# A change to a kernel

A Trainium2 kernel in raw Bass. Each change is traced through the code before it is run; then its result is given, and at the end why.

## The inputs

From the reference program:

~~~python
kernel_name = 'mk_recurrent_d1_jaxref_r4_a6d66e'
_drawn_inputs = setup_inputs
def setup_inputs(seed: int=0):
    np.random.seed(seed)
    _w = jnp.asarray
    def _L0_attn_setup():
        import jax, jax.numpy as jnp
        import numpy as np
        THETA = 10000.0
        def _rope_tables(seq_len, dk, dtype):
            pos = jnp.arange(seq_len, dtype=jnp.float32)[:, None]
            k = jnp.arange(dk // 2, dtype=jnp.float32)[None, :]
            angle = pos / THETA ** (2.0 * k / dk)
            return (jnp.sin(angle).astype(dtype), jnp.cos(angle).astype(dtype))
        def _apply_rope(t, sin, cos):
            even = t[..., 0::2]
            odd = t[..., 1::2]
            even_out = even * cos - odd * sin
            odd_out = even * sin + odd * cos
            out = jnp.stack([even_out, odd_out], axis=-1)
            return out.reshape(t.shape)
        key = jax.random.key(seed)
        ks = jax.random.split(key, 5)
        b, s, d = (2, 512, 256)
        std = np.sqrt(2.0 / (d + d))
        return {'x': jax.random.normal(ks[0], (b, s, d), dtype=jnp.float32), 'wq': jax.random.normal(ks[1], (d, d), dtype=jnp.float32) * std, 'wk': jax.random.normal(ks[2], (d, d), dtype=jnp.float32) * std, 'wv': jax.random.normal(ks[3], (d, d), dtype=jnp.float32) * std, 'wo': jax.random.normal(ks[4], (d, d), dtype=jnp.float32) * std}
    _L0_attn_in = _L0_attn_setup()
    def _L0_ffn_setup():
        import jax, jax.numpy as jnp
        import numpy as np
        DIM = 256
        HIDDEN = 768
        SCALE = 1.0 / 127.0
        def _dequant(w_int, dtype):
            return w_int.astype(dtype) * jnp.asarray(SCALE, dtype)
        key = jax.random.key(seed)
        k_x, k_g, k_u, k_d = jax.random.split(key, 4)
        x = jax.random.normal(k_x, (4, 512, DIM), dtype=jnp.float32)
        w_gate = jax.random.randint(k_g, (HIDDEN, DIM), -127, 128, dtype=jnp.int32)
        w_up = jax.random.randint(k_u, (HIDDEN, DIM), -127, 128, dtype=jnp.int32)
        w_down = jax.random.randint(k_d, (DIM, HIDDEN), -127, 128, dtype=jnp.int32)
        return {'x': x, 'w_gate': w_gate, 'w_up': w_up, 'w_down': w_down}
    _L0_ffn_in = _L0_ffn_setup()
    _d = {'L0_attn_x': _L0_attn_in['x'], 'L0_attn_wq': _L0_attn_in['wq'], 'L0_attn_wk': _L0_attn_in['wk'], 'L0_attn_wv': _L0_attn_in['wv'], 'L0_attn_wo': _L0_attn_in['wo'], 'L0_ffn_w_gate': _L0_ffn_in['w_gate'], 'L0_ffn_w_up': _L0_ffn_in['w_up'], 'L0_ffn_w_down': _L0_ffn_in['w_down']}
    _x0 = _d['L0_attn_x']
    _d['L0_attn_x'] = jax.random.normal(jax.random.fold_in(jax.random.key(seed), 1), (8, 1024, 256), dtype=_x0.dtype)
    del _x0
    return _d
def setup_inputs(seed=0):
    import zlib
    import numpy as np
    out = dict(_drawn_inputs(seed))
    spreads = {}
    factors = {}
    for name, (base, spread) in spreads.items():
        noise = np.random.default_rng([zlib.crc32(name.encode()), seed]).standard_normal(out[name].shape)
        drawn = base * np.exp(spread * noise) if base else spread * noise
        out[name] = jnp.asarray(drawn.astype(out[name].dtype))
    for name, factor in factors.items():
        out[name] = (out[name] * factor).astype(out[name].dtype)
    return out
~~~

## The kernel

This version passes the check below. Parts that the changes do not touch are left out, as marked.

~~~python
import concourse.bass as bass
from concourse import mybir
from contextlib import ExitStack
F32 = mybir.dt.float32
F16 = mybir.dt.float16
BF16 = mybir.dt.bfloat16
I32 = mybir.dt.int32
ACT = mybir.ActivationFunctionType
ALU = mybir.AluOpType
AX = mybir.AxisListType
P = 128
B, S, D = 8, 1024, 256
H, DK = 16, 16
# ... lines 14 to 17 left out
KD = D // P
MH = HID // P
CH = 512
CT = CH // P
HALVES = S // CH
PAIRS = DK // 2
GH = 4
NG = H // GH
QB = S // P
# ... lines 27 to 33 left out
SLOTS = 3
# ... lines 35 to 42 left out
        self.sem = ctx.enter_context(nc.semaphore(name))
# ... lines 44 to 47 left out
    def after(self, step, count=None):
# ... lines 49 to 51 left out
def wait(eng, stage, step, count=None):
    eng.wait_ge(stage.sem, stage.after(step, count))
def hold(eng, sem):
    eng.sem_inc(sem, 1)
def earlier(step, n):
    return step[0], step[1] - n
class Chain:
    def __init__(self, eng, sem):
        self.eng, self.sem, self.n = eng, sem, 0
# ... lines 61 to 64 left out
def project_phase(nc, ps, keep, x, wq, wk, wv, wo, w_gate, w_up, w_down, cs, scratch):
    q_parts_d, k_parts_d, v_d, gate_d = scratch
    ident, identh, woT, gs, g_st = keep["ident"], keep["identh"], keep["woT"], keep["gs"], keep["g_st"]
    pick, future, exp_table, s_c = keep["pick"], keep["future"], keep["exp_table"], keep["s_c"]
    ctx = ExitStack()
    with ctx:
        sb = lambda n, s, d: ctx.enter_context(nc.sbuf_tensor(n, s, d))
        sem = lambda n: ctx.enter_context(nc.semaphore(n))
# ... lines 73 to 106 left out
        t_pe, t_hi, t_lo = stage("t_pe", 1), stage("t_hi", 1), stage("t_lo", 1)
# ... lines 108 to 140 left out
        def normalise(dve, step):
            c = step[1] % HALVES
            wait(dve, x_hi, earlier(step, 1))
            wait(dve, x_lo, earlier(step, 1))
            wait(dve, ln_rs, step)
            for a in range(CT):
                ins = dve.tensor_scalar(xn[:, a], xs[:, c, a], mv[:, a, 0:1], rstd[:, a:a + 1],
                                        ALU.subtract, ALU.mult)
            ins.then_inc(ln_xn.sem, 1)
# ... lines 150 to 256 left out
                ch(dve.tensor_tensor(keep["oscale"][:, :], winv[:, 2:3], winv[:, 3:4], ALU.mult))
# ... lines 258 to 320 left out
        with nc.Block() as block:
# ... lines 322 to 358 left out
            def low_part(eng, step, i):
                wait(eng, rot_add, step, i + 1)
                wait(eng, part_hi, step, i + 1)
                eng.tensor_tensor(parts[i][step[1]][:, 1], rr[i][:, :, :], parts[i][step[1]][:, 0],
                                  ALU.subtract).then_inc(part_lo[i].sem, 1)
            def low(eng, step, m):
                if m in (0, LOW_POOL):
                    wait(eng, down_pe, earlier(step, 1))
                wait(eng, hid_hi, step, m + 1)
                eng.tensor_tensor(hl[:, m], h32[:, m % NH], hh[:, m], ALU.subtract).then_inc((lo_pool if m < LOW_POOL else lo_dve).sem, 1)
# ... lines 369 to 371 left out
            def _(dve):
                for s in (t_lo, rot_mul, hid, part_lo[0], lo_dve):
                    s.start(dve)
                def take_low(step):
                    wait(dve, t_pe, step)
                    dve.tensor_copy(xTl.rearrange("p k s -> p (k s)")[:, :], ps[:, T0 + 1, :].bitcast(F16)).then_inc(t_lo.sem, 1)
                dve.wait_ge(s_const, 16)
                def rotate(step, i, pe_stage):
                    c = step[1]
                    wait(dve, rot_add, earlier(step, 1), i + 1)
# ... lines 382 to 386 left out
                def hidden(step, m):
# ... lines 388 to 391 left out
                    dve.scalar_tensor_tensor(out=h32[:, m % NH], in0=ps[:, FFN[m] + 1, :], scalar=QSCALE * HSCALE,
                                             in1=sg[:, m % NH], op0=ALU.mult, op1=ALU.mult).then_inc(hid.sem, 1)
# ... lines 394 to 413 left out
            def _(pool):
# ... lines 415 to 432 left out
                def rotated(step, i):
                    wait(pool, part_hi, earlier(step, 1), i + 1)
                    wait(pool, part_lo[i], earlier(step, 1))
                    wait(pool, rot_mul, step, i + 1)
                    pool.tensor_tensor(rr[i][:, :, :], tq[i][:, :, 0, :], tq[i][:, :, 1, :], ALU.add).then_inc(rot_add.sem, 1)
# ... lines 438 to 450 left out
            def _(act):
                for s in (t_hi, part_hi, v_act, silu, hid_hi, gate_act):
                    s.start(act)
                def take_high(step):
                    wait(act, t_pe, step)
                    act.activation(xTh.rearrange("p k s -> p (k s)")[:, :], ps[:, T0, :].bitcast(F16), ACT.Copy).then_inc(t_hi.sem, 1)
                def high_part(step, i):
                    wait(act, qk_st, earlier(step, 2))
                    wait(act, rot_add, step, i + 1)
                    act.activation(parts[i][step[1]][:, 0], rr[i][:, :, :], ACT.Copy).then_inc(part_hi.sem, 1)
                def values(step):
                    wait(act, v_st, earlier(step, 1))
                    wait(act, v_pe, step)
                    act.activation(vs[:, :, :, 0:DK].rearrange("p a h v -> p (a h) v"),
                                   ps[:, V0:V0 + 2, :].rearrange("p c (h v) -> p (c h) v", v=DK),
                                   ACT.Copy).then_inc(v_act.sem, 1)
                def gate(step, m):
# ... lines 468 to 470 left out
                    act.activation(sg[:, m % NH], ps[:, FFN[m], :], ACT.Silu, scale=QSCALE).then_inc(silu.sem, 1)
                def high(step, m):
                    if m == 0:
                        wait(act, down_pe, earlier(step, 1))
                    wait(act, hid, step, m + 1)
                    act.activation(hh[:, m], h32[:, m % NH], ACT.Copy).then_inc(hid_hi.sem, 1)
                take_high((0, 0))
                def chunk(step, more):
# ... lines 479 to 498 left out
                    wait(act, g_st, earlier(step, 2))
                    for j in range(2):
                        wait(act, down_pe, step, j + 1)
                        act.activation(gs[:, step[1], 2 * j:2 * j + 2].rearrange("p a d -> p (a d)"), ps[:, V0 + j, :],
                                       ACT.Silu, scale=QSCALE / HSCALE).then_inc(gate_act.sem, 1)
                over_batches(act, chunk)
            @block.tensor
            def _(pe):
                for s in (q_pe, k_pe, v_pe, gu_pe, down_pe):
                    s.start(pe)
                def transposes(step):
                    wait(pe, t_lo, earlier(step, 1))
                    wait(pe, t_hi, earlier(step, 1))
# ... lines 512 to 520 left out
                def chunk(step, more):
                    wait(pe, t_hi, step)
                    wait(pe, t_lo, step)
                    products = ((xTh, 0), (xTl, 0), (xTh, 1))
                    terms = [(kd, xx, wp) for kd in range(KD) for xx, wp in products]
                    for i, done in enumerate((q_pe, k_pe)):
                        wait(pe, hid, earlier(step, 1), (MH, MH - 1)[i])
# ... lines 528 to 532 left out
                    wait(pe, gate_act, earlier(step, 1))
# ... lines 534 to 577 left out
def key_units():
    units = []
    for c in range(S // CH):
        for kb in range((c + 1) * CT):
            lo = max(kb * P, c * CH)
# ... lines 583 to 592 left out
    for qb, lo, slot in ((1, 0, 0), (5, CH, 1), (6, CH, 1), (2, 0, 0)):
        units.append((slot, [(j, qb, lo, 2 * P) for j in range(PAIR)]))
    for (q0, lo0), (q1, lo1), slot in (((0, 0), (4, CH), 1), ((2, 2 * P), (6, 6 * P), 2)):
        units.append((slot, [(j, q, lo, P) for j in range(PAIR) for q, lo in ((q0, lo0), (q1, lo1))]))
# ... lines 597 to 607 left out
def attention_phase(nc, ps, keep, x, scratch, out):
    q_parts_d, k_parts_d, v_d, gate_d = scratch
    ident, identh, woT, escale, oscale = (keep[n] for n in ("ident", "identh", "woT", "escale", "oscale"))
    pick, future, exp_table, s_c = keep["pick"], keep["future"], keep["exp_table"], keep["s_c"]
    MAXU, EXPU = query_units(), key_units()
# ... lines 613 to 618 stand in the diff
    ctx = ExitStack()
    with ctx:
        sb = lambda n, s, d: ctx.enter_context(nc.sbuf_tensor(n, s, d))
        sem = lambda n: ctx.enter_context(nc.semaphore(n))
        stage = lambda n, k: Stage(ctx, nc, n, k, NG)
        for g in range(1, NG):
# ... lines 625 to 629 left out
        mxp = [sb(f"mxp{i}", [P, GH, QB, SLOTS_Q], F32) for i in range(2)]
        mxa = [sb(f"mxa{i}", [P, GH * QB], F32) for i in range(2)]
        mneg = sb("mneg", [GH * QB, P], F32)
        mp = sb("mp", [GH * QB, MAXROWS, P], F16)
# ... lines 634 to 648 stand in the diff
        mx_join, mx_t, mx_neg, mx_parts = stage("mx_join", 1), stage("mx_t", 1), stage("mx_neg", 1), stage("mx_parts", MAXROWS)
        mx_ld = stage("mx_ld", 16 * 2 * MAXROWS)
        st_pe, expo, causal = stage("st_pe", NU), stage("expo", NU), stage("causal", ND)
        pv_pe, o_act, o_pe = stage("pv_pe", NSTEP), stage("o_act", 2), stage("o_pe", 2)
        o_rec, o_norm = stage("o_rec", 2), stage("o_norm", 2)
        o_ld = [sem(f"o_ld{c}") for c in range(HALVES)]
        t_hi, t_lo, t_tr, t_ev, t_wo, t_out, t_mul, t_add = (Stage(ctx, nc, n, 1, QB) for n in (
            "ta_hi", "ta_lo", "t_tr", "t_ev", "t_wo", "t_out", "t_mul", "t_add"))
        o_st = [Stage(ctx, nc, f"o_st{c}", 16, 1) for c in range(HALVES)]
# ... lines 658 to 661 left out
        x_v, gate_v, out_v = halves(x), halves(gate_d), halves(out)
        def nth(step, n):
            b, g = step
            d = (g + n) // NG
            return (b + d if d else b), (g + n) % NG
        def ahead(step, n):
            b, g = step
            return not isinstance(b, int) or b * NG + g + n < B * NG
# ... lines 670 to 677 left out
        def slot_of(turn):
            return 2 * (turn % SLOTS)
        ORDER = "EMEMEMEMEMEMEMEMEMEMEEMEEMEEMEMEMEMEM-M"
        E_TURN, M_TURN = ([t for t, kind in enumerate(ORDER) if kind == k] for k in "EM")
        TURNS = len(ORDER)
        assert TURNS % SLOTS == 0 and len(E_TURN) == NU and len(M_TURN) == NM
        def wait_slot(pe, step, turn):
            while True:
                turn -= SLOTS
                if turn < 0 and step == (0, 0):
                    ms, u = first_maxima[turn]
                    wait(pe, max_dve, ms, u + 1)
                    return
                if turn < 0:
                    step, turn = nth(step, -1), turn + TURNS
                if ORDER[turn] == "E":
                    wait(pe, expo, step, E_TURN.index(turn) + 1)
                    return
                todo = maxima_of(step)
                if ORDER[turn] == "M" and M_TURN.index(turn) < len(todo):
                    ms, u = todo[M_TURN.index(turn)]
# ... lines 699 to 714 stand in the diff
                return (CT if c else 0) + kb if c else kb
            last_of = {}
            for u in range(NU):
                last_of[key_step(u)] = u
            V_AT = (9, 13, 15, 15, 20, 23, 26, 34, 37, TURNS + 1, TURNS + 3, TURNS + 7)
            late = [s for s in range(NSTEP) if V_AT[s] >= TURNS]
            TAKE1, OUT1, NORM1 = 3, 17, 9
            TAKE0, OUT0, NORM0 = 8, 23, 10
# ... lines 723 to 728 stand in the diff
            def _(sp):
                mx_ld.start(sp)
                for s in o_st:
# ... lines 732 to 736 left out
                def load_max(step):
                    g = step[1]
                    wait(sp, st_pe, earlier(step, NG))
# ... lines 740 to 751 left out
                def load_output(b, c):
                    if isinstance(b, int) and b == 0 and c == 0:
                        wait(sp, g_st, (B - 1, HALVES - 1))
                    wait(sp, t_add, (b - 1, (c + 1) * CT - 1))
                    sp.dma_start(gt[:, c], gate_v[b, c]).then_inc(o_ld[c], 16)
                    sp.dma_start(xt[:, c], x_v[b, c]).then_inc(o_ld[c], 16)
                def store_output(b, c):
                    wait(sp, t_add, (b, (c + 1) * CT - 1))
                    sp.dma_start(out_v[b, c], zt[:, c]).then_inc(o_st[c].sem, 16)
                def group(step, prev):
                    b, g = step
                    if ahead(step, 3):
                        wait(sp, st_pe, earlier(step, 1))
                        load_stacks(sp, keep, parts_d, nth(step, 3))
                    if prev:
                        if ahead(step, 1):
                            wait(sp, pv_pe, nth(step, -1))
                            load_v(nth(step, 1))
                    before = output_tiles((b, 1))[0]
                    if g == 1 and before:
                        load_output(b - 1, 1)
                    if g == NG - 1:
                        if before:
                            store_output(b - 1, 0)
                        load_output(b, 0)
                    if ahead(step, 1):
# ... lines 778 to 790 stand in the diff
                    s.start(pool)
                for g in range(1, NG):
                    ins = pool.memset(ks[g][:, :, :], MAX_UNIT)
                ins.then_inc(s_cl, 1)
                def split_max(step):
                    wait(pool, mx_ld, earlier(step, 1))
                    wait(pool, mx_neg, step)
                    hold(pool, s_held)
                    pool.tensor_scalar(mp[:, 0], mneg[:, :], 1.0, 0.0, ALU.mult, ALU.add).then_inc(mx_parts.sem, 1)
                    wait(pool, mx_parts, step, 1)
                    pool.tensor_tensor(mp[:, 1], mneg[:, :], mp[:, 0], ALU.subtract).then_inc(mx_parts.sem, 1)
                def mask(step, n):
                    kb, lo, w, hs = EXPU[diag_units[n]]
                    s = key_step(diag_units[n])
                    blk = pr[s % PROBS].rearrange("p (t j) s -> p t j s", t=2)[:, :, hs[0]:hs[-1] + 1, 0:P]
                    wait(pool, expo, step, diag_units[n] + 1)
                    hold(pool, s_held)
                    pool.affine_select(out=blk, in_=blk, compare_op=ALU.is_ge, fill=0.0, base=0,
                                       pattern=[[0, 2], [0, len(hs)], [1, P]], channel_multiplier=-1).then_inc(causal.sem, 1)
                def split_tile(tile):
# ... lines 811 to 830 stand in the diff
                    for u in range(NU):
                        if u == SPLIT_AT and ahead(step, 1):
                            split_max(nth(step, 1))
                        if u in diag_units:
                            mask(step, diag_units.index(u))
                        for i in range(2):
                            if u == HALVE[i] and tiles[i]:
# ... lines 838 to 849 stand in the diff
                par, n = step[1] % 2, 2 * len(pieces)
                per = GH * QB // n
                if u == 0:
                    wait(dve, mx_join, earlier(step, 2))
# ... lines 854 to 856 left out
                dve.tensor_reduce(dst, ps[:, slot:slot + 2, :].rearrange("p t (n s) -> p (t n) s", s=w),
                                  axis=AX.X, op=ALU.max).then_inc(max_dve.sem, 1)
            def join_max(dve, step):
                par = step[1] % 2
                wait(dve, mx_t, earlier(step, 2))
                wait(dve, max_dve, step)
                dve.tensor_reduce(mxa[par][:, :], mxp[par].rearrange("p h q s -> p (h q) s"), axis=AX.X,
                                  op=ALU.max).then_inc(mx_join.sem, 1)
            def negate_max(dve, step):
                wait(dve, mx_parts, earlier(step, 1))
                wait(dve, mx_t, step)
                dve.tensor_scalar(mneg[:, :], ps[0:GH * QB, M0, 0:P], -1.0 / MAX_UNIT, None, ALU.mult).then_inc(mx_neg.sem, 1)
            @block.vector
            def _(dve):
# ... lines 871 to 876 left out
                def normalise(step, c):
                    o = ps[:, M0, :].rearrange("p (r v) -> p r v", v=VW)
                    b, g = step
                    if g == 0 and b > 1:
                        wait(dve, t_lo, (b - 2, (c + 1) * CT - 1))
                    wait(dve, o_norm, earlier(step, 1), c + 1)
                    wait(dve, o_pe, step, c + 1)
                    dve.reciprocal(rec[:, c], o[:, :, DK]).then_inc(o_rec.sem, 1)
                    wait(dve, o_rec, step, c + 1)
                    dve.tensor_tensor(an[b % 2][:, c * CT:(c + 1) * CT, g * GH * DK:(g + 1) * GH * DK].rearrange("p q (h e) -> p q h e", e=DK),
                                      o[:, :, 0:DK].rearrange("p (q h) e -> p q h e", h=GH),
                                      rec[:, c].rearrange("p (q h) -> p q h", h=GH).unsqueeze(3).to_broadcast([P, CT, GH, DK]),
                                      ALU.mult).then_inc(o_norm.sem, 1)
# ... lines 890 to 894 left out
                def group(step, prev):
                    todo = maxima_of(step)
                    for n in range(NU):
                        if n < len(todo):
                            ms, u = todo[n]
                            maximum(dve, ms, u, slot_of(M_TURN[n]))
                            if u == NM - 1:
                                join_max(dve, ms)
                        if n == NORM1 and prev:
                            normalise(nth(step, -1), 1)
                        if n == NORM0:
# ... lines 906 to 913 stand in the diff
                    s.start(act)
                act.wait_ge(s_c, 10)
                act.activation(exp_table[:, :], exp_table[:, :], ACT.Exp).then_inc(s_held, 1)
                exp_scale = act.alloc_register("exp_scale")
                act.load(exp_scale, escale[0:1, 0:1].bitcast(I32))
                out_scale = act.alloc_register("out_scale")
                act.load(out_scale, oscale[0:1, 0:1].bitcast(I32))
                def exponentials(step, u):
                    kb, lo, w, hs = EXPU[u]
                    s = key_step(u)
# ... lines 924 to 930 stand in the diff
                def take_output(step, c):
                    wait(act, o_pe, earlier(step, 1), c + 1)
# ... lines 933 to 946 stand in the diff
                        exponentials(step, u)
                        for i in range(2):
                            if u == EV[i] and tiles[i]:
                                take_tile(tiles[i], M0)
                            if u == MUL[i] and tiles[i]:
                                take_product(tiles[i], M0)
                        if u == TAKE1 and prev:
# ... lines 954 to 964 stand in the diff
                    s.start(pe)
                pe.wait_ge(s_c, 9)
                def queries_by_keys(step, u, slot):
# ... lines 968 to 979 left out
                    if any(masked):
                        for half in range(2):
                            for t in range(2):
                                r = slice(t * TILE, (t + 1) * TILE)
                                o = ps[:, slot + t, :].rearrange("p (n s) -> p n s", s=w)[:, :, w - P + half * TILE:w]
                                ins = pe.matmul(o, pick[r, half ^ t, :], future[r, half ^ t, 0:len(pieces), half * TILE:P],
                                                start=False, stop=half == 1, skip_group_check=True)
# ... lines 987 to 996 stand in the diff
                            r = slice(t * TILE, t * TILE + ROWS)
                            ins = pe.matmul(ps[:, slot + t, n * w:(n + 1) * w], ks[g][r, j, kb * P:(kb + 1) * P],
                                            qs[g][r, j, lo:lo + w], start=n == 0, stop=True, skip_group_check=True)
                    ins.then_inc(st_pe.sem, 1)
                def times_v(step, s):
                    b, g = step
                    c = 0 if s < CT else 1
                    kb = s if s < CT else s - CT
                    lo = max(kb * P - c * CH, 0)
                    if s == 0:
                        pe.wait_ge(v_ld[g % 2], b * 32 + 16 * (g // 2) + 16)
                    if kb == 0:
                        wait(pe, o_act, *((step, 1) if c else (earlier(step, 1), 2)))
                    nd = [n for n, u in enumerate(diag_units) if key_step(u) == s]
                    if nd:
                        wait(pe, causal, step, nd[-1] + 1)
                    wait(pe, expo, step, last_of[s] + 1)
                    for j in range(GH):
                        ins = pe.matmul(ps[VW * j:VW * (j + 1), O0, lo:CH], vt[g % 2][:, kb, j, :],
                                        pr[s % PROBS][:, j, 0:CH - lo], start=kb == 0, stop=kb == (c + 1) * CT - 1)
                    ins.then_inc(pv_pe.sem, 1)
                def transpose_max(step):
                    wait(pe, o_norm, earlier(step, 1), 1)
                    wait(pe, mx_join, step)
                    pe.matmul(ps[0:GH * QB, M0, 0:P], mxa[step[1] % 2][:, :], ident[:, :],
                              start=True, stop=True).then_inc(mx_t.sem, 1)
                def transpose_output(step, c, tile=None):
                    if c == 0:
# ... lines 1025 to 1031 stand in the diff
                    for a in range(CT):
                        ins = pe.transpose(ps[:, M0, a * P:(a + 1) * P], ot[:, c, a * P:(a + 1) * P], ident[:, :])
                    ins.then_inc(o_pe.sem, 1)
                def transpose_tile(tile, bank):
                    wait(pe, t_lo, tile)
                    for lo in range(2):
# ... lines 1038 to 1050 stand in the diff
                    if n >= SLOTS:
                        wait(pe, max_dve, first_maxima[n - SLOTS][0], first_maxima[n - SLOTS][1] + 1)
                    queries_by_keys(ms, u, slot_of(n - len(first_maxima)))
                    if (ms, u) == ((0, 0), NM - 1):
                        transpose_max((0, 0))
                pe.wait_ge(s_cl, 1)
                def group(step, prev):
                    todo = maxima_of(step)
                    tiles = output_tiles(step)
                    for n in range(TURNS):
                        if ORDER[n] == "E":
                            keys_by_queries(step, E_TURN.index(n))
                        if ORDER[n] == "M" and M_TURN.index(n) < len(todo):
                            wait_slot(pe, step, n)
                            queries_by_keys(*todo[M_TURN.index(n)], slot_of(n))
                        for s in range(NSTEP):
                            if V_AT[s] == n:
                                times_v(step, s)
                            if prev and V_AT[s] == n + TURNS:
                                times_v(nth(step, -1), s)
                        if n == TR[0] and tiles[0]:
                            wait(pe, t_out, earlier(tiles[0], 1))
                            transpose_tile(tiles[0], M0)
                        if n == TR[1] and tiles[1]:
                            if ahead(step, 1):
                                wait(pe, mx_neg, nth(step, 1))
                            else:
                                wait(pe, o_norm, step, 1)
                            transpose_tile(tiles[1], M0)
                        for i in range(2):
                            if n == WO[i] and tiles[i]:
                                project_tile(tiles[i], M0)
                        if n == OUT1 and prev:
                            transpose_output(nth(step, -1), 1, tiles[0])
                        if n == OUT0:
# ... lines 1086 to 1105 stand in the diff
    k_parts_d = nc.dram_tensor("k_parts_d", [B, PARTS * 2 * P, S], F16).ap()
    v_d = nc.dram_tensor("v_d", [B, QB, P, H * VW], F32).ap()
    gate_d = nc.dram_tensor("gate_d", [B, S, D], F32).ap()
    with ExitStack() as ctx:
        ps = ctx.enter_context(nc.psum_tensor("ps", [P, 8, 512], F32))
        keep = {"ident": ctx.enter_context(nc.sbuf_tensor("ident", [P, P], F32)),
                "identh": ctx.enter_context(nc.sbuf_tensor("identh", [P, P], F16)),
                "woT": ctx.enter_context(nc.sbuf_tensor("woT", [P, 2, KD, D], F16)),
                "oscale": ctx.enter_context(nc.sbuf_tensor("oscale", [P, 1], F32)),
                "pick": ctx.enter_context(nc.sbuf_tensor("pick", [P, 2, P], BF16)),
                "future": ctx.enter_context(nc.sbuf_tensor("future", [P, 2, 4, P], BF16)),
                "exp_table": ctx.enter_context(nc.sbuf_tensor("exp_table", [1, 1], F32)),
                "s_c": ctx.enter_context(nc.semaphore("s_c")),
                "escale": ctx.enter_context(nc.sbuf_tensor("escale", [P, 1], F32)),
                "gs": ctx.enter_context(nc.sbuf_tensor("gs", [P, HALVES, CT, D], F32)),
                "qs": [ctx.enter_context(nc.sbuf_tensor("qs0", [P, PAIR, S], F16))],
                "ks": [ctx.enter_context(nc.sbuf_tensor("ks0", [P, PAIR, S], F16))],
                "qk_ld": [ctx.enter_context(nc.semaphore(f"qk_ld{g}")) for g in range(NG)],
# ... lines 1124 to 1148 left out
~~~

## The check

Each version is built for the chip and then run in the instruction-level simulator with its race detector on. The run must end, and the outputs must be finite and agree with the reference within bounds. A version can fail by a data race, a semaphore race, a deadlock, NaN or inf, wrong values, a read of memory that it has not written, or a refusal by the build. The simulator fills memory that was never written with NaN and refuses most reads of bytes that still belong to an earlier tile.

## Change 1, to the kernel above

~~~diff
--- before.py
+++ after.py
@@ -613,6 +613,7 @@
     NM, NU = len(MAXU), len(EXPU)
     SHIFT = 8
     PROBS = 4
+    TILES = 4
     NSTEP = sum((c + 1) * CT for c in range(S // CH))
     diag_units = [u for u, (kb, lo, w, hs) in enumerate(EXPU) if lo == kb * P]
     ND = len(diag_units)
@@ -634,15 +635,17 @@
         ot = sb("ot", [P, 2, CH], F32)
         rec = sb("rec", [P, 2, CT * GH], F32)
         an = [sb(f"an{i}", [P, QB, D], F32) for i in range(2)]
-        ah = sb("ah", [P, 2, 2, D], F16)
+        ah = sb("ah", [P, TILES, 2, D], F16)
         gt = sb("gt", [P, HALVES, CT, D], F32)
         xt = sb("xt", [P, HALVES, CT, D], F32)
         zt = sb("zt", [P, HALVES, CT, D], F32)
-        ws = sb("ws", [P, 2, D], F32)
-        yt = sb("yt", [P, 2, D], F32)
-        aT = sb("aT", [P, 2, 2, KD, P], F16)
+        ws = sb("ws", [P, TILES, D], F32)
+        yt = sb("yt", [P, TILES, D], F32)
+        aT = sb("aT", [P, TILES, 2, KD, P], F16)
         s_held = sem("s_held2")
         s_cl = sem("s_cl")
+        s_end = [sem(f"s_end{i}") for i in range(2)]
+        s_stored = sem("s_stored")
         s_unfilled = sem("s_unfilled")
         v_ld = [sem(f"v_ld{g}") for g in range(2)]
         max_pe, max_dve = stage("max_pe", NM), stage("max_dve", NM)
@@ -699,16 +702,24 @@
                     wait(pe, max_dve, ms, u + 1)
                     return
         with nc.Block() as block:
-            def over_groups(group):
+            LAST = B - 1, NG - 1
+            def over_groups(group, last_group):
                 for b in range(B):
                     for g in range(NG):
-                        group((b, g), (b, g) != (0, 0))
+                        if (b, g) == LAST:
+                            last_group(LAST, nth(LAST, -1))
+                        else:
+                            group((b, g), (b, g) != (0, 0))
             def output_tiles(step):
                 b, g = step
                 tiles = ((b - 2, QB - 1), (b - 1, 0)) if g == 0 else ((b - 1, 2 * g - 1), (b - 1, 2 * g))
                 return [None if isinstance(t[0], int) and t[0] < 0 else t for t in tiles]
-            last_tiles = [(B - 2, QB - 1)] + [(B - 1, t) for t in range(QB)]
-            TILE_BANKS = SLOTS
+            last_tiles = [(B - 2, t) for t in range(2 * (NG - 1) - 1, QB)] + [(B - 1, t) for t in range(CT)]
+            end_tiles = [(B - 1, t) for t in range(CT, QB)]
+            def score_slot(step, u):
+                return 2 * (u % 2) if step == LAST else slot_of(E_TURN[u])
+            def tile_bank(i):
+                return 2 * (SLOTS - 1) + i % 2
             def key_step(u):
                 kb, lo, w, hs = EXPU[u]
                 c = lo // CH
@@ -723,6 +734,10 @@
             MAXT, NEG, SPLIT_AT = 27, 11, 16
             HALVE, ADD = (0, 9), (8, 19)
             TR, EV, WO, MUL = (5, 29), (2, 16), (7, 32), (7, 17)
+            V_BEFORE, V_LAST = (0, 1, 1), (3, 5, 6, 7, 9, 11, 13, 15, 17, 19, NU, NU)
+            TR_LAST, WO_LAST = (2, 5, 8, 12, 13, 16, 17), (4, 7, 10, 14, 15, 18, 19)
+            OUT1_LAST, OUT0_LAST, TAKE1_LAST, TAKE0_LAST = 4, 9, 2, 8
+            HALVE_LAST, ADD_LAST = (-1, 1, 5, 11, 11, 12, 13), (6, 8, 10, 14, 15, 17, 19)
             def step_before(step, s, n):
                 return (step, s - n + 1) if s >= n else (earlier(step, 1), NSTEP + s - n + 1)
             @block.sync
@@ -778,13 +793,16 @@
                         load_max(nth(step, 1))
                     if g == 0 and output_tiles(step)[0]:
                         store_output(b - 2, 1)
-                over_groups(group)
+                over_groups(group, group)
                 store_output(B - 2, 1)
                 load_output(B - 1, 1)
-                for c in range(HALVES):
-                    store_output(B - 1, c)
-                for c in range(HALVES):
-                    wait(sp, o_st[c], (B - 1, 0))
+                store_output(B - 1, 0)
+                for i, (b, t) in enumerate(end_tiles):
+                    sp.wait_ge(s_end[i % 2], i // 2 + 1)
+                    sp.dma_start(out_v[b, 1][:, t % CT], zt[:, 1, t % CT]).then_inc(s_stored, 16)
+                wait(sp, o_st[0], (B - 1, 0))
+                wait(sp, o_st[1], (B - 2, 0))
+                sp.wait_ge(s_stored, 16 * len(end_tiles))
             @block.gpsimd
             def _(pool):
                 for s in (mx_parts, causal, t_hi, t_lo, t_mul, t_add):
@@ -811,20 +829,24 @@
                     b, t = tile
                     src = an[b % 2][:, t]
                     wait(pool, o_norm, (b, NG - 1), t // CT + 1)
-                    wait(pool, t_tr, earlier(tile, 2))
-                    pool.tensor_scalar(ah[:, t % 2, 0], src, 1.0, 0.0, ALU.mult, ALU.add).then_inc(t_hi.sem, 1)
+                    wait(pool, t_tr, earlier(tile, TILES))
+                    pool.tensor_scalar(ah[:, t % TILES, 0], src, 1.0, 0.0, ALU.mult, ALU.add).then_inc(t_hi.sem, 1)
                     wait(pool, t_hi, tile)
-                    pool.tensor_tensor(ah[:, t % 2, 1], src, ah[:, t % 2, 0], ALU.subtract).then_inc(t_lo.sem, 1)
+                    pool.tensor_tensor(ah[:, t % TILES, 1], src, ah[:, t % TILES, 0], ALU.subtract).then_inc(t_lo.sem, 1)
+                def add_gated(tile):
+                    b, t = tile
+                    c = t // CT
+                    wait(pool, o_st[c], (b - 1, 0))
+                    wait(pool, t_mul, tile)
+                    return pool.tensor_tensor(zt[:, c, t % CT], yt[:, t % TILES], xt[:, c, t % CT], ALU.add)
                 def add_tile(tile):
                     b, t = tile
                     c = t // CT
                     if t % CT == 0:
                         pool.wait_ge(o_ld[c], b * 32 + 32)
                     wait(pool, t_out, tile)
-                    pool.tensor_tensor(yt[:, t % 2], ws[:, t % 2], gt[:, c, t % CT], ALU.mult).then_inc(t_mul.sem, 1)
-                    wait(pool, o_st[c], (b - 1, 0))
-                    wait(pool, t_mul, tile)
-                    pool.tensor_tensor(zt[:, c, t % CT], yt[:, t % 2], xt[:, c, t % CT], ALU.add).then_inc(t_add.sem, 1)
+                    pool.tensor_tensor(yt[:, t % TILES], ws[:, t % TILES], gt[:, c, t % CT], ALU.mult).then_inc(t_mul.sem, 1)
+                    add_gated(tile).then_inc(t_add.sem, 1)
                 split_max((0, 0))
                 def group(step, prev):
                     tiles = output_tiles(step)
@@ -838,12 +860,20 @@
                                 split_tile(tiles[i])
                             if u == ADD[i] and tiles[i]:
                                 add_tile(tiles[i])
-                over_groups(group)
-                for i, tile in enumerate(last_tiles):
-                    split_tile(tile)
-                    if i:
-                        add_tile(last_tiles[i - 1])
-                add_tile(last_tiles[-1])
+                def last_group(step, prev):
+                    split_tile(last_tiles[0])
+                    for u in range(NU):
+                        if u in diag_units:
+                            mask(step, diag_units.index(u))
+                        for i, tile in enumerate(last_tiles):
+                            if u == HALVE_LAST[i]:
+                                split_tile(tile)
+                            if u == ADD_LAST[i]:
+                                add_gated(tile).then_inc(t_add.sem, 1)
+                over_groups(group, last_group)
+                for i, tile in enumerate(end_tiles):
+                    if i % 2 == 0:
+                        add_gated(tile).then_inc(s_end[0], 1)
             def maximum(dve, step, u, slot):
                 at, pieces = MAXU[u]
                 j, qb, lo, w = pieces[0]
@@ -906,8 +936,60 @@
                             normalise(step, 0)
                         if n == NEG and ahead(step, 1):
                             negate_max(dve, nth(step, 1))
-                over_groups(group)
-                normalise((B - 1, NG - 1), 1)
+                def take_tile(tile, bank):
+                    wait(dve, t_ev, earlier(tile, 1))
+                    wait(dve, t_wo, earlier(tile, TILES))
+                    wait(dve, t_tr, tile)
+                    dve.tensor_copy(aT[:, tile[1] % TILES].rearrange("p l k t -> p (l k t)"),
+                                    ps[:, bank, 0:D].bitcast(F16)).then_inc(t_ev.sem, 1)
+                def gate_product(tile, bank):
+                    b, t = tile
+                    c = t // CT
+                    if t % CT == 0 or tile == last_tiles[0]:
+                        dve.wait_ge(o_ld[c], b * 32 + 32)
+                    wait(dve, t_mul, earlier(tile, 1))
+                    wait(dve, t_wo, tile)
+                    dve.scalar_tensor_tensor(out=yt[:, t % TILES], in0=ps[:, bank, D:2 * D], scalar=oscale[:, 0:1], in1=gt[:, c, t % CT],
+                                             op0=ALU.mult, op1=ALU.mult).then_inc(t_mul.sem, 1)
+                def split_tile(tile):
+                    b, t = tile
+                    src = an[b % 2][:, t]
+                    wait(dve, t_lo, earlier(tile, 1))
+                    wait(dve, t_tr, earlier(tile, TILES))
+                    wait(dve, o_norm, LAST)
+                    dve.tensor_copy(ah[:, t % TILES, 0], src).then_inc(t_hi.sem, 1)
+                    wait(dve, t_hi, tile)
+                    dve.tensor_tensor(ah[:, t % TILES, 1], src, ah[:, t % TILES, 0], ALU.subtract).then_inc(t_lo.sem, 1)
+                def last_group(step, prev):
+                    take = lambda i: take_tile(last_tiles[i], tile_bank(i))
+                    product = lambda i: gate_product(last_tiles[i], tile_bank(i))
+                    take(0)
+                    product(0)
+                    normalise(prev, 1)
+                    take(1)
+                    product(1)
+                    take(2)
+                    normalise(step, 0)
+                    product(2)
+                    take(3)
+                    take(4)
+                    product(3)
+                    product(4)
+                    take(5)
+                    take(6)
+                    product(5)
+                    product(6)
+                    normalise(step, 1)
+                over_groups(group, last_group)
+                for tile in end_tiles:
+                    split_tile(tile)
+                for i, tile in enumerate(end_tiles):
+                    b, t = tile
+                    gate_product(tile, i)
+                    if i % 2:
+                        wait(dve, t_mul, tile)
+                        wait(dve, o_st[1], (b - 1, 0))
+                        dve.tensor_tensor(zt[:, 1, t % CT], yt[:, t % TILES], xt[:, 1, t % CT], ALU.add).then_inc(s_end[1], 1)
             @block.scalar
             def _(act):
                 for s in (expo, o_act, t_ev, t_out):
@@ -924,7 +1006,7 @@
                     prev = step_before(step, s, PROBS)
                     wait(act, pv_pe, *prev)
                     wait(act, st_pe, step, u + 1)
-                    slot = slot_of(E_TURN[u])
+                    slot = score_slot(step, u)
                     act.activation(pr[s % PROBS].rearrange("p (t j) s -> p t j s", t=2)[:, :, hs[0]:hs[-1] + 1, 0:w],
                                    ps[:, slot:slot + 2, 0:w * len(hs)].rearrange("p t (j s) -> p t j s", s=w),
                                    ACT.Exp, scale=exp_scale).then_inc(expo.sem, 1)
@@ -933,14 +1015,14 @@
                     wait(act, pv_pe, step, CT if c == 0 else NSTEP)
                     act.activation(ot[:, c], ps[:, O0, :], ACT.Copy).then_inc(o_act.sem, 1)
                 def take_tile(tile, bank):
-                    wait(act, t_wo, earlier(tile, 2))
+                    wait(act, t_wo, earlier(tile, TILES))
                     wait(act, t_tr, tile)
-                    act.activation(aT[:, tile[1] % 2], ps[:, bank, 0:D].bitcast(F16).rearrange("p (l k t) -> p l k t", l=2, k=KD),
+                    act.activation(aT[:, tile[1] % TILES], ps[:, bank, 0:D].bitcast(F16).rearrange("p (l k t) -> p l k t", l=2, k=KD),
                                    ACT.Copy).then_inc(t_ev.sem, 1)
                 def take_product(tile, bank):
-                    wait(act, t_mul, earlier(tile, 2))
+                    wait(act, t_mul, earlier(tile, TILES))
                     wait(act, t_wo, tile)
-                    act.activation(ws[:, tile[1] % 2], ps[:, bank, D:2 * D], ACT.Copy, scale=out_scale).then_inc(t_out.sem, 1)
+                    act.activation(ws[:, tile[1] % TILES], ps[:, bank, D:2 * D], ACT.Copy, scale=out_scale).then_inc(t_out.sem, 1)
                 def group(step, prev):
                     tiles = output_tiles(step)
                     for u in range(NU):
@@ -954,11 +1036,18 @@
                             take_output(nth(step, -1), 1)
                         if u == TAKE0:
                             take_output(step, 0)
-                over_groups(group)
-                take_output((B - 1, NG - 1), 1)
-                for i, tile in enumerate(last_tiles):
-                    take_tile(tile, slot_of(i))
-                    take_product(tile, slot_of(i))
+                def last_group(step, prev):
+                    for u in range(NU):
+                        exponentials(step, u)
+                        if u == TAKE1_LAST:
+                            take_output(prev, 1)
+                        if u == TAKE0_LAST:
+                            take_output(step, 0)
+                    take_output(step, 1)
+                over_groups(group, last_group)
+                for i, tile in enumerate(end_tiles):
+                    wait(act, t_ev, earlier(tile, 1))
+                    take_tile(tile, i)
             @block.tensor
             def _(pe):
                 for s in (max_pe, mx_t, st_pe, pv_pe, o_pe, t_tr, t_wo):
@@ -987,10 +1076,15 @@
                     ins.then_inc(max_pe.sem, 1)
                 def keys_by_queries(step, u):
                     kb, lo, w, hs = EXPU[u]
-                    g, slot = step[1], slot_of(E_TURN[u])
+                    g, slot = step[1], score_slot(step, u)
                     if u == 0:
                         wait(pe, mx_ld, step)
-                    wait_slot(pe, step, E_TURN[u])
+                    if step != LAST:
+                        wait_slot(pe, step, E_TURN[u])
+                    elif u < 2:
+                        wait_slot(pe, step, u)
+                    else:
+                        wait(pe, expo, step, u - 1)
                     hold(pe, s_held)
                     for n, j in enumerate(hs):
                         for t in range(2):
@@ -1025,7 +1119,7 @@
                         wait(pe, o_norm, earlier(step, 1))
                     elif tile:
                         wait(pe, t_out, tile)
-                    else:
+                    elif ahead(step, 1):
                         wait(pe, mx_neg, nth(step, 1))
                     wait(pe, o_norm, step, c)
                     wait(pe, o_act, step, c + 1)
@@ -1038,13 +1132,13 @@
                         for kd in range(KD):
                             o = (lo * KD + kd) * P
                             ins = pe.transpose(ps[:, bank, 0:D].bitcast(F16)[:, o:o + P],
-                                               ah[:, tile[1] % 2, lo, kd * P:(kd + 1) * P], identh[:, :])
+                                               ah[:, tile[1] % TILES, lo, kd * P:(kd + 1) * P], identh[:, :])
                     ins.then_inc(t_tr.sem, 1)
                 def project_tile(tile, bank):
                     wait(pe, t_ev, tile)
                     terms = [(kd, al, wl) for kd in range(KD) for al, wl in ((0, 0), (1, 0), (0, 1))]
                     for n, (kd, al, wl) in enumerate(terms):
-                        ins = pe.matmul(ps[:, bank, D:2 * D], aT[:, tile[1] % 2, al, kd, :], woT[:, wl, kd, :],
+                        ins = pe.matmul(ps[:, bank, D:2 * D], aT[:, tile[1] % TILES, al, kd, :], woT[:, wl, kd, :],
                                         start=n == 0, stop=n == len(terms) - 1)
                     ins.then_inc(t_wo.sem, 1)
                 for n, (ms, u) in enumerate(first_maxima):
@@ -1086,20 +1180,39 @@
                             transpose_output(step, 0)
                         if n == MAXT and ahead(step, 1):
                             transpose_max(nth(step, 1))
-                over_groups(group)
-                for s in late:
-                    times_v((B - 1, NG - 1), s)
-                def next_tile(i):
-                    if i >= TILE_BANKS:
-                        wait(pe, t_out, last_tiles[i - TILE_BANKS])
-                    transpose_tile(last_tiles[i], slot_of(i))
-                wait(pe, max_dve, (B - 1, NG - 1))
-                next_tile(0)
-                transpose_output((B - 1, NG - 1), 1, output_tiles((B - 1, NG - 1))[1])
-                for i in range(len(last_tiles)):
-                    if i + 1 < len(last_tiles):
-                        next_tile(i + 1)
-                    project_tile(last_tiles[i], slot_of(i))
+                def last_group(step, prev):
+                    for u in range(NU):
+                        keys_by_queries(step, u)
+                        for n, s in enumerate(late):
+                            if V_BEFORE[n] == u:
+                                times_v(prev, s)
+                        for s in range(NSTEP):
+                            if V_LAST[s] == u:
+                                times_v(step, s)
+                        for i, tile in enumerate(last_tiles):
+                            if u == TR_LAST[i]:
+                                if i < 2:
+                                    wait_slot(pe, step, SLOTS - 1)
+                                else:
+                                    wait(pe, t_mul, last_tiles[i - 2])
+                                transpose_tile(tile, tile_bank(i))
+                            if u == WO_LAST[i]:
+                                project_tile(tile, tile_bank(i))
+                        if u == OUT1_LAST:
+                            transpose_output(prev, 1, output_tiles(prev)[1])
+                        if u == OUT0_LAST:
+                            transpose_output(step, 0)
+                    for s in range(NSTEP):
+                        if V_LAST[s] == NU:
+                            times_v(step, s)
+                    transpose_output(step, 1)
+                over_groups(group, last_group)
+                wait(pe, expo, LAST)
+                for i, tile in enumerate(end_tiles):
+                    transpose_tile(tile, i)
+                    if i:
+                        project_tile(end_tiles[i - 1], i - 1)
+                project_tile(end_tiles[-1], len(end_tiles) - 1)
 def program(nc, x, wq, wk, wv, wo, w_gate, w_up, w_down, cs, out):
     nc.disable_value_cache = True
     q_parts_d = nc.dram_tensor("q_parts_d", [B, PARTS * 2 * P, S], F16).ap()
~~~

### Trace

1. Hunks in order.
- `TILES = 4`.
- `ah`, `ws`, `yt`, `aT` grow from 2 to 4 slots. New semaphores `s_end[0..1]` and `s_stored`.
- `over_groups` takes `last_group`. New lists `last_tiles` and `end_tiles`, plus `score_slot` and `tile_bank`.
- Schedule tuples for the last group.
- SP stores the end tiles one by one.
- Pool: `t % TILES`, `add_gated`, its own `last_group`, and adds of end tiles 0 and 2.
- DVE: `take_tile`, `gate_product`, `split_tile`, `last_group`, and an end loop.
- ACT: `TILES`, `score_slot`, `last_group`, and an end `take_tile`.
- PE: slot waits, `elif ahead`, `last_group`, and an end loop.

2. Space. Growth per partition is ah 2x1024 B, ws 2x1024, yt 2x1024 and aT 2x1024 = 8 KiB. The full total cannot be formed, since allocations are left out.

3. Tiles. With B=8, NG=4, QB=8 and CT=4, `last_tiles` = (6,5),(6,6),(6,7),(7,0),(7,1),(7,2),(7,3). That is 7, matching every seven-entry tuple. `end_tiles` = (7,4)..(7,7). Step (7,2) handled (6,3) and (6,4), so none is skipped or doubled. ORDER holds 20 E, 18 M and one dash, 39 turns; NU=20. `late` has three steps, matching V_BEFORE.

4. PSUM banks in the last group. Scores use banks 0-3 through `2 * (u % 2)` and tiles use banks 4 and 5. Does PE overwrite unread scores? u<2 calls `wait_slot(pe, step, u)`; later units wait `expo` at u-1, which covers unit u-2, the same slot. Tiles 0 and 1 wait for turn slot 2, and later ones wait `t_mul` of tile i-2, the last reader of that bank. End tiles use banks 0-3 after `wait(pe, expo, LAST)`. Each bank goes transposes, ACT read, `t_ev`, project, `t_wo`, DVE read. Closed.

5. M0. `transpose_output(prev, 1, output_tiles(prev)[1])` waits `t_out` for (6,4), which ACT increments in step (7,2). No last tile uses M0. `elif ahead` drops only a wait for a nonexistent step (8,0). Closed.

6. Loads. `gate_product((6,5))` waits `o_ld[1]` at 6*32+32=224, seven pairs of loads. The eighth pair waits `t_add` (6,7). (7,0) and (7,4) wait 256. The `xt` reads on Pool follow `t_mul` from DVE, which follows the load wait. Closed.

7. Semaphores with a changed incrementing engine. `t_ev`: ACT up to (6,4), then DVE after `wait(dve, t_ev, earlier(tile, 1))`, then ACT again after the same wait. `t_mul`: DVE waits the previous tile before its first increment. `t_hi`/`t_lo`: DVE's first split waits `t_lo` (7,3), after Pool's last. `s_end[0]` has only Pool and `s_end[1]` only DVE; SP waits 1,1,2,2. `s_stored` is waited only at the full 64. `o_st` waits are 128 for half 0 and 112 for half 1, matching 8 and 7 stores. No semaphore race appears.

8. Deadlock. PE u=2 transposes (6,5) after Pool's first split. DVE takes it, PE u=4 projects, and DVE multiplies; then PE's OUT1 at u=4 follows ACT's take at u=2. Middle: OUT0 at u=9 needs ACT's take at 8, which needs V step 3 at u=7. That needs early masks, ahead of Pool's add at 6. DVE normalises half 0, and Pool splits (7,0) and (7,1) at 11; PE transposes them at 12 and 13. End: Pool's masks precede its adds within one u, and PE's project at 19 releases the last add. The probability ring holds: unit 19 (step 11) needs V step 7, issued at 15. This assumes unit order by block, partly left out. No cycle.

9. Buffers `ah` and `aT`. `ah` reuse waits `t_tr` of `earlier(tile, TILES)`; `aT` reuse waits `t_wo` likewise. Both are direct waits on the last reader. Closed.

10. Buffer `yt` has a new cross-engine reuse: DVE writes `yt[:, t % TILES]` in `gate_product`, Pool reads it in `add_gated`. Formerly Pool did both. `gate_product` waits only `o_ld`, `t_mul` of the previous tile and `t_wo` of its own tile. `t_mul` marks the write, not Pool's read. Is the Pool read of four tiles earlier ordered by some indirect path?
- (6,5)..(7,0) replace (6,1)..(6,4). Pool's splits of these new tiles come after its adds in step (7,2), and `t_lo` -> `t_tr` -> `t_ev` -> `t_wo` carries that to DVE.
- (7,1) replaces (6,5): Pool adds at 6 and splits at 11. (7,2): add at 8, split at 12. (7,3): add at 10, split at 13. Ordered by the same chain, since each Q7 core takes its share of instructions in order.

11. End tiles: DVE itself does the split, so `t_lo` no longer comes from Pool. Slots 0,1,2 were read by Pool's adds of (7,0),(7,1),(7,2) at u=14,15,17. The remaining Pool-to-DVE path is `causal` -> `times_v` -> `o_act`/`o_pe` -> `normalise(step, 1)`. Units 18 and 19 are diagonal under the block order, so their masks follow those adds and PE waits for them. Those three close.

12. Slot 3: (7,7) replaces (7,3), whose add has `ADD_LAST[6]` = 19. In Pool's loop body at u=19, `mask(step, ...)` comes first and `add_gated((7,3))` after. Hence even a mask at unit 19 increments `causal` before this add. What does Pool increment after or with it? `t_add` for (7,3), then `s_end[0]`.
- `t_add` (7,3) is waited by SP in `store_output(B - 1, 0)`.
- `s_end[0]` is waited by SP only.
- DVE's wait `o_st[1]`, (6,0), is 112, met by `store_output(B - 2, 1)`, which SP issues before that `t_add` wait.
- End `o_ld[1]` = 256 comes from a load issued before it as well.
- PE's end waits are `expo`, `t_lo`/`t_hi` from DVE and `t_ev` from ACT; ACT waits `t_wo`, `t_tr`, `t_ev`. None depends on Pool's add.
So the Pool read of `yt[:, 3]` for (7,3) and the DVE write of `yt[:, 3]` for (7,7) are ordered by nothing. The Trainium skill's overview says engines run in parallel and synchronise only through semaphores. In time the read will usually be long finished, but a detector following semaphores sees the pair as unordered.

13. `zt` elsewhere. End tiles write half 1 after `o_st[1]` of (6,0) on both engines. SP reads each piece after its `s_end`. Stepping is on the free dimension and operands are legal: one PSUM input on DVE, none on Pool. Closed.

14. Forecast. Arithmetic, banks, counts and progress close. The riskiest access, the DVE write of `yt` slot 3 in the final `gate_product`, has no line that orders it after Pool's last `t_add` read. A data race report is expected first; values would probably be right otherwise. The remaining doubt is whether the detector reports a pair so far apart in time.

Verdict before the run: it fails with a data race (chance of passing: 17 in 100).

### Result

The version failed with a data race.

~~~text
RaceCondition: Single-core race (core 0)
WRITE(yt) without proper synchronization with prior op READ(yt) which is Pool instruction #869, but this WRITE is only synchronized with Pool instructions through #868.
Prior Instruction I-5381 :  PL TensorTensor wait:S[t_mul]>=70 out=[dt.float32@zt_set+768:[[2048, 128], [1, 256]]] in=[dt.float32@yt_set+768:[[1024, 128], [1, 256]], dt.float32@xt_set+768:[[2048, 128], [1, 256]]] op=AluOpType.add  update:S[t_add]++1
Current Instruction I-7196 : DVE TensorScalarPtr wait:S[t_wo]>=74 out=[dt.float32@yt_set+768:[[1024, 128], [1, 256]]] in=[dt.float32@ps_set+1792:[[4096, 128], [1, 256]], dt.float32@oscale_set:[[1, 128], [1, 1]], dt.float32@gt_set+1792:[[2048, 128], [1, 256]]] op0=AluOpType.mult reverse0=False op1=AluOpType.mult reverse1=False apply_transpose=False is_tensor_scalar_addr=False is_scalar_tensor_tensor=True is_tensor_tensor_scan=False negate_second_output=False  update:S[t_mul]++1
~~~

## Trying a fix

Step 12 found this fault. Pool #869 is `add_gated((7,3))`, reading `yt` at +768 (slot 3) behind `t_mul`>=70; the DVE write behind `t_wo`>=74 is `gate_product((7,7), 3)`. DVE is ordered only through Pool #868, so it needs a wait on `t_add` four tiles back.

~~~diff
--- before.py
+++ after.py
@@ -949,4 +949,5 @@
                         dve.wait_ge(o_ld[c], b * 32 + 32)
                     wait(dve, t_mul, earlier(tile, 1))
+                    wait(dve, t_add, earlier(tile, TILES))
                     wait(dve, t_wo, tile)
                     dve.scalar_tensor_tensor(out=yt[:, t % TILES], in0=ps[:, bank, D:2 * D], scalar=oscale[:, 0:1], in1=gt[:, c, t % CT],
~~~

`t_add` rises when Pool's read of the slot is complete, and only Pool increments it. End tiles wait for (7,0) to (7,3), all of which increment `t_add`; the seven last tiles wait for (6,1) to (7,3) less (7,0) to (7,3), that is up to (6,7), whose adds already precede their products. No cycle or space is added. A second race hidden behind the first is the remaining risk. Chance of passing: 87 in 100.

The patched version passed the check.

The run confirms that the added wait closes the reported race and hides no second one in this check; the patched version was not run on a chip. The patch cures the fault. By steps 10 and 11, only the product of (7,7) lacked the order, so the wait is redundant for the other tiles. Another place is the end loop, before `gate_product(tile, i)`. The change is kept whole.

## Why change 1 failed

The rule is that engines are ordered only through semaphores, as the Trainium skill's overview says, so a write on one engine that reuses a slot needs the completion of the other engine's read of it. `t_mul` marks the product's write, not the read. Before the change Pool issued both the `yt` write and its read, and its own wait on `t_mul` of the tile between, an increment by a Pool compute instruction issued after that read, protected the slot. The hazard is real in principle; whether a chip's Pool could lag that far was not run.

The trace in hindsight. The forecast was right, and step 12 decided it. The result settles the doubt whether the detector reports so distant a pair. The patch adds the wait for every tile, so its pass alone does not single out slot 3; the message and steps 10 to 12 do.

Step 12 has one false detail: "PE's end waits are `expo`, `t_lo`/`t_hi` from DVE". `transpose_tile` waits for `t_lo` only; the finding is unaffected. Step 4 also says that each bank goes through an "ACT read". That holds for the end tiles only: in the last group DVE's own `take_tile` reads the bank and increments `t_ev`, as step 8 says. The bank order stays closed.

Steps 7 and 12 give `o_st` waits of 128 and 112, which assume no starting offset in `Stage`, whose lines are left out. The message shows one for other stages: the 60th tile waits `t_mul` >= 70, the 64th `t_wo` >= 74. Steps 8 and 11 took the block order from left-out lines; the message fits step 11.

To carry over. When a buffer's write moves to another engine while its reader stays, check that the new writer is ordered after the completion of the reader's last use of that slot, either by a wait on the reader's own completion semaphore or by a chain of waits that starts from a later compute instruction or a drain of the reader, as from a later compute instruction for slots 0 to 2 here. Check the final reuse, where an indirect path may end one instruction short.
